# A change to a kernel

A Trainium2 kernel in raw Bass. Each change is traced through the code before it is run; then its result is given, and at the end why.

## The inputs

From the reference program:

~~~python
kernel_name = 'mk_adaln_d2_jaxref_r4_6d61d8'
~~~

The reference program's inputs, by name, type and shape:

~~~text
L0_attn_query: float32 [4, 2048, 256]
L0_attn_Wq: float32 [256, 256]
L0_attn_bq: float32 [256]
L0_attn_Wk: float32 [256, 256]
L0_attn_bk: float32 [256]
L0_attn_Wv: float32 [256, 256]
L0_attn_bv: float32 [256]
L0_attn_Wo: float32 [256, 256]
L0_attn_bo: float32 [256]
L0_attn_proj: float32 [16, 64, 16]
L0_ffn_Wr: float32 [48, 256]
L0_ffn_W1: float32 [48, 4, 256, 256]
L0_ffn_b1: float32 [48, 4, 256]
L0_ffn_W2: float32 [48, 4, 256, 64]
L0_ffn_b2: float32 [48, 4, 64]
L0_c: float32 [4, 256]
L0_wmod: float32 [256, 1536]
L1_attn_A_log: float32 [16, 256]
L1_attn_B: float32 [16, 256]
L1_attn_C: float32 [256, 16]
L1_attn_D: float32 [256]
L1_ffn_W_r: float32 [256, 256]
L1_ffn_W_k: float32 [256, 256]
L1_ffn_W_v: float32 [256, 256]
L1_ffn_mu_r: float32 [256]
L1_ffn_mu_k: float32 [256]
L1_c: float32 [4, 256]
L1_wmod: float32 [256, 1536]
~~~

## The kernel

This version passes the check below. Parts that the changes do not touch are left out, as marked.

~~~python
from contextlib import ExitStack
from itertools import chain, islice
import concourse.bass as bass
from concourse import mybir
F32 = mybir.dt.float32
BF16 = mybir.dt.bfloat16
I32 = mybir.dt.int32
U16 = mybir.dt.uint16
ALU = mybir.AluOpType
ACT = mybir.ActivationFunctionType
AX_X = mybir.AxisListType.X
P = 128
B, N, D = 4, 2048, 256
T = B * N
NT = T // P
TB = N // P
KH = D // P
G = 4
NG = NT // G
BG = TB // G
H, J = 16, 64
DH = D // H
# ... lines 23 to 30 left out
CHUNK = T // CHUNKS
LEVELS = 8
# ... lines 33 to 35 left out
HALF = T // 2
LN_EPS = 1e-05
EPS_FEAT, EPS_DEN = 0.0001, 0.01
NORM = DH ** -0.25
# ... lines 40 to 46 stand in the diff
    def up(self):
        self.n += 1
        return self.n
class Core:
    def __init__(self, nc, stack):
        self.nc, self.stack = nc, stack
        self.dve_step = Steps(self.sem("dve_step"))
        self.pool_step = Steps(self.sem("pool_step"))
    def sem(self, name, stack=None):
        return (stack or self.stack).enter_context(self.nc.semaphore(name))
    def sems(self, name, n, stack=None):
        return [self.sem(f"{name}{i}", stack) for i in range(n)]
    def sbuf(self, name, shape, dtype=F32, stack=None):
        return (stack or self.stack).enter_context(self.nc.sbuf_tensor(name, shape, dtype))
def view(ap, *dims, at=0):
    return bass.AP(ap.tensor, ap.offset + at, [list(ap.ap[0]), *[list(d) for d in dims]])
def everyone(ap):
    return bass.AP(ap.tensor, ap.offset, [[0, P], *[list(d) for d in ap.ap]])
# ... lines 65 to 77 left out
def constants(c):
# ... lines 79 to 82 left out
    c.minus_half = c.sbuf("minus_half", [P, G])
    c.zero = c.sbuf("zero", [P, D])
    c.made = c.sem("constants_made")
# ... lines 86 to 89 left out
    pool.memset(c.head_sum[:, :], 0.5 * NORM * NORM).then_inc(c.made, 1)
    pool.wait_ge(c.made, 1)
    pool.affine_select(out=c.ident[:, :], in_=c.ident[:, :], compare_op=ALU.not_equal, fill=1.0,
                       base=0, pattern=[[-1, P]], channel_multiplier=1)
    pool.affine_select(out=c.head_sum[:, :], in_=c.head_sum[:, :], compare_op=ALU.is_ge, fill=0.0,
                       base=0, pattern=[[-DH, H // KH]], channel_multiplier=1).then_inc(c.made, 1)
    pool.wait_ge(c.made, 2)
    pool.affine_select(out=c.head_sum[:, :], in_=c.head_sum[:, :], compare_op=ALU.is_ge, fill=0.0,
                       base=DH - 1, pattern=[[DH, H // KH]], channel_multiplier=-1).then_inc(c.made, 1)
MADE = 3
def modulation(c, a, mod_dram, stored):
    nc = c.nc
    pe, act, dve, sp = nc.tensor, nc.scalar, nc.vector, nc.sync
    with ExitStack() as st:
        def sb(name, shape):
            return c.sbuf(name, shape, stack=st)
        cs, sg, csT, w, mod, sign, mag = [], [], [], [], [], [], []
        for l in range(2):
            cs.append(sb(f"cond{l}", [B, D]))
# ... lines 109 to 115 stand in the diff
        sigmoid_done, cond_turned, mod_product = c.sem("sigmoid_done", st), c.sems("cond_turned", 2, st), c.sems("mod_product", 2, st)
        mod_step = c.sems("mod_step", 2, st)
        def sp_program():
            for l in range(2):
# ... lines 120 to 126 stand in the diff
                act.wait_ge(ld_cond[l], 16)
                act.activation(sg[l][:, :], cs[l][:, :], ACT.Sigmoid).then_inc(sigmoid_done, 1)
        def pe_program():
            for l in range(2):
                pe.wait_ge(mod_step[l], 1)
                if l == 0:
                    pe.wait_ge(c.made, MADE)
                for k in range(KH):
                    t = pe.transpose(c.ps[4 * l][:, k * B:(k + 1) * B], sg[l][:, k * P:(k + 1) * P], c.ident[0:B, 0:B])
                t.then_inc(cond_turned[l], 1)
            for l in range(2):
                pe.wait_ge(mod_step[l], 2)
# ... lines 139 to 144 left out
        def dve_program():
            for l in range(2):
                dve.wait_ge(sigmoid_done, l + 1)
                dve.wait_ge(ld_cond[l], 16)
                dve.tensor_tensor(sg[l][:, :], cs[l][:, :], sg[l][:, :], ALU.mult).then_inc(mod_step[l], 1)
            for l in range(2):
                dve.wait_ge(cond_turned[l], 1)
                dve.tensor_copy(csT[l][:, :, :].rearrange("p k b -> p (k b)"), c.ps[4 * l][:, 0:KH * B]).then_inc(mod_step[l], 1)
            for l in range(2):
                dve.wait_ge(mod_product[l], 1)
                for n in range(3):
# ... lines 156 to 175 stand in the diff
        act_program()
        pe_program()
# ... lines 178 to 180 left out
        used = [*ld_cond, *ld_wmod, sigmoid_done, *cond_turned, *mod_product, *mod_step]
# ... lines 182 to 193 left out
def mod_rows(sp, dst, mod_dram, section, sem):
    sp.dma_start(dst, everyone(mod_dram[:, section, :])).then_inc(sem, 16)
def mod_columns(sp, dst, mod_dram, section, sem):
    for k in range(KH):
        sp.dma_start(dst[:, k, :], mod_dram[:, section, k * P:(k + 1) * P].rearrange("b p -> p b")).then_inc(sem, 16)
def attention_order():
    order = []
    def steps(name, i, n, ends_open=False):
        for part in range(n):
            order.append((name, part, i))
            if part < n - 1 or not ends_open:
                yield
    def once(name, i):
        order.append((name, 0, i))
    def queries(b, unfinished):
        side = iter(())
# ... lines 210 to 216 stand in the diff
                if t - lag in range(b * TB, b * TB + TB):
                    lagged.append(steps(name, t - lag, n, ends_open))
# ... lines 219 to 221 left out
            if t - 3 >= b * TB and (t - 3) % G == G - 1:
                run(side)
                side = steps("router", (t - 3) // G, 8)
        unfinished.append(side)
    def key_groups(b):
        return chain(*[steps("key", g, 8) for g in range(b * BG, (b + 1) * BG)])
# ... lines 228 to 233 left out
    for b in range(B + 1):
        streams = []
        if b:
            streams.append(queries(b - 1, unfinished))
        if b < B:
            lag = KEY_LAG if b else 0
            streams.append(after(lag, keys[b]))
            streams.append(after(lag or 4, key_features(b)))
        run(in_turn(*streams))
        if b < B:
            ahead = [islice(keys[b + 1], STEPS_AHEAD)] if b + 1 < B else []
            run(in_turn(steps("key_sums", b, 4), *unfinished, *ahead))
        else:
# ... lines 247 to 258 stand in the diff
        def sem(name):
            used.append(c.sem(name, st))
            return used[-1]
        def sems(name, n):
            return [sem(f"{name}{i}") for i in range(n)]
        def sb(name, shape, dtype=F32):
            return c.sbuf(name, shape, dtype, stack=st)
        wq, wk, wv = (sb(f"w{n}T", [P, KH, D]) for n in "qkv")
        wo_b = sb("woT_gated", [P, B, KH, D])
        wr = sb("wrT", [P, KH, EX])
        feat = sb("features", [P, KH, 512])
# ... lines 270 to 284 stand in the diff
            ga_row = c.sbuf("ga_rows", [P, B, D], stack=tmp)
            nats = [c.sbuf(f"nat_{n}", [P, KH, D], stack=tmp) for n in ("Wq", "Wk", "Wv", "Wo", "Wr")]
# ... lines 287 to 291 left out
            def sp_weights():
                with nc.allow_non_contiguous_dma(reason="a few hundred words"):
                    for i, bias in enumerate((a["L0_attn_bq"], a["L0_attn_bk"])):
                        sp.dma_start(bcol[:, i, :], bias.rearrange("(k p) -> p k", p=P)).then_inc(ld_small, 16)
# ... lines 296 to 305 stand in the diff
                sp.wait_ge(blocks_cleared, 1)
                for h in range(H):
                    at = h % (H // KH) * DH
                    sp.dma_start(blocks[h % 2 * J:h % 2 * J + J, h // 2, at:at + DH], a["L0_attn_proj"][h]).then_inc(ld_proj, 16)
# ... lines 310 to 313 left out
            def pe_weights():
                for n in range(5):
                    pe.wait_ge(ld_weight[n], 16 * len(rows[n]))
# ... lines 317 to 353 left out
        xr = sb("x_again", [P, 2, G, D])
        h2 = sb("expert_in", [P, G, D])
        st_ = sb("ln_stats", [P, 2, G, 6])
        mv, mv2 = sb("ln_mean_var", [P, 2, G, 2]), sb("ln2_mean_var", [P, 2, G, 2])
        rs, rs2 = sb("ln_rstd", [P, 2, 2, G]), sb("ln2_rstd", [P, 2, 2, G])
# ... lines 359 to 382 left out
        vsum = view(u[:, 0, 0, 0:1], [1, D])
        ld_x, ld_xr, st_x1 = sems("ld_x", 2), sems("ld_xr", 2), sems("st_x1", 2)
# ... lines 385 to 389 left out
        hT_ready, k_ready, q_ready, v_ready, diag_ready = (sem(n) for n in ("hT_ready", "k_ready", "q_ready", "v_ready", "diag_ready"))
        ek_ready, eq_ready, eT_ready, oT_ready, h2T_ready, lg_ready = (sem(n) for n in ("ek_ready", "eq_ready", "eT_ready", "oT_ready", "h2T_ready", "lg_ready"))
# ... lines 392 to 398 stand in the diff
        for name, part, i in order:
            first_use[name, part, i] = len(emptied)
            if (name, part) == ("key", 0):
                emptied += [(hT_ready, 2 * i + 1), (hT_ready, 2 * i + 2)]
            elif (name, part) == ("key", 1):
                emptied += [(k_ready, 2 * i + 1), (k_ready, 2 * i + 2)]
            elif name == "key" and part in (2, 3):
                emptied += [(q_ready, 2 * i + part - 1)]
            elif name == "key" and part in (4, 5):
                emptied += [(v_ready, 2 * i + part - 3)]
            elif name == "key":
# ... lines 410 to 416 left out
        def work(step, n=0):
            return WORK[(first_use[step] + n) % 2]
        def work_emptied(step, n=0):
            at = first_use[step] + n - 2
# ... lines 421 to 423 left out
        def pool_program():
# ... lines 425 to 432 left out
            for name, part, i in order:
                if name == "norm" or (name, part) == ("key", 4) and i + 1 < NG:
                    g = i if name == "norm" else i + 1
                    pool.wait_ge(ln_aggr, g + 1)
                    rstd_of(mv[:, g % 2], rs[:, g % 2]).then_inc(rstd, 1)
# ... lines 438 to 447 left out
                elif (name, part) == ("query_out", 0):
# ... lines 449 to 451 left out
                    pool.tensor_tensor(ut, ut, es2[:, :, :], ALU.add).then_inc(es_added, 1)
                elif (name, part) == ("query_finish", 0):
                    g = i // G
                    xs = xr[:, g % 2, i % G, :]
                    pool.wait_ge(ld_xr[g % 2], slot_loads(g))
                    pool.tensor_tensor(xs, xs, bo_b[:, i // TB, :], ALU.add).then_inc(biased, 1)
                elif (name, part) == ("router", 0):
                    pool.wait_ge(ln2_aggr, i + 1)
                    rstd_of(mv2[:, i % 2], rs2[:, i % 2]).then_inc(rstd2, 1)
                elif name == "router" and 2 <= part <= 5:
# ... lines 462 to 477 stand in the diff
                    for g in range(2):
                        sp.dma_start(xt[:, g], x_t[:, g * G:g * G + G, :]).then_inc(ld_x[g], 16)
                elif (name, part) == ("key", 1) and i + 2 < NG:
                    sp.wait_ge(x_turned, 2 * i + 2)
                    sp.dma_start(xt[:, s], x_t[:, (i + 2) * G:(i + 2) * G + G, :]).then_inc(ld_x[s], 16)
                elif name == "load_again":
                    if i >= 2:
# ... lines 485 to 499 stand in the diff
                if name == "key":
                    s = i % 2
# ... lines 502 to 518 left out
                    elif part in (4, 5):
                        bank = ps[work(step)]
                        pe.wait_ge(*work_emptied(step))
                        for t in range(2):
                            at = (2 * (part - 4) + t) * P
# ... lines 524 to 527 left out
                    else:
# ... lines 529 to 531 left out
                        for t in range(G):
                            for k in range(KH):
                                at = t * H + k * (H // KH)
# ... lines 535 to 548 left out
                elif name == "key_sums":
# ... lines 550 to 560 left out
                    elif part == 3:
                        pe.wait_ge(sums_dve, 8 * i + 6)
                        pe.wait_ge(sums_act, 5 * i + 2)
                        for t in range(TB):
                            pe.wait_ge(factored, TB * i + t + 1)
                            pe.wait_ge(ek_ready, TB * i + t + 1)
                            for pair in range(NPAIR):
                                at = 64 * (pair % 2)
# ... lines 569 to 575 left out
                        for pair in range(NPAIR):
                            at = 64 * (pair % 2)
# ... lines 578 to 626 left out
                elif (name, part) == ("router", 6):
                    pe.wait_ge(h2_mod, i + 1)
                    for k in range(KH):
                        bank = ps[work(step, k)]
                        pe.wait_ge(*work_emptied(step, k))
                        for t in range(G):
                            m = pe.transpose(bank[:, t * P:t * P + P], h2[:, t, k * P:k * P + P], c.ident[:, :])
                        m.then_inc(h2_turned, 1)
                elif (name, part) == ("router", 7):
# ... lines 636 to 640 left out
                    m.then_inc(logits_mm, 1)
        def act_program():
# ... lines 643 to 653 stand in the diff
                        for k in range(KH):
                            act.wait_ge(x_turned, 2 * i + k + 1)
                            act.activation(hT[:, s, k, :], ps[work(step, k)][:, :], ACT.Identity, bias=sa_col[:, k, b:b + 1],
                                           scale=ca_col[:, k, b:b + 1]).then_inc(hT_ready, 1)
                    elif part == 1:
                        if i >= 2:
                            act.wait_ge(kdash, 8 * (i - 1))
                        for m_ in range(KH):
                            act.wait_ge(proj_mm, 4 * i + m_ + 1)
                            act.activation(kT[:, s, m_, :], ps[work(step, m_)][:, :], ACT.Identity, bias=bcol[:, 1, m_:m_ + 1],
                                           scale=1.0).then_inc(k_ready, 1)
                    elif part in (2, 3):
                        m_, at = part - 2, i % BG * 512
                        if i >= BG:
                            act.wait_ge(qdash, 8 * (i - BG + 1))
                        act.wait_ge(proj_mm, 4 * i + 3 + m_)
                        act.activation(qT[:, m_, at:at + 512], ps[work(step)][:, :], ACT.Identity, bias=bcol[:, 0, m_:m_ + 1],
                                       scale=1.0).then_inc(q_ready, 1)
                    elif part in (6, 7):
                        at = i % BG * G
# ... lines 674 to 681 left out
                elif (name, part) == ("key_sums", 2):
# ... lines 683 to 686 left out
                    act.activation(evs[:, :, 0:DH], ps[FIN][:, 0:D].rearrange("p (h d) -> p h d", h=H), ACT.Copy,
                                   scale=EPS_FEAT).then_inc(sums_act, 1)
# ... lines 689 to 692 left out
                elif (name, part) == ("key_sums", 3):
# ... lines 694 to 696 left out
                    act.activation(es2[:, :, :].rearrange("p h d -> p (h d)"), ps[SUM][:, 0:H * VW], ACT.Copy,
                                   scale=EPS_FEAT).then_inc(sums_act, 1)
# ... lines 699 to 724 left out
        def dve_program():
# ... lines 726 to 750 left out
            for step in order:
# ... lines 752 to 847 left out
                elif (name, part) == ("router", 0):
                    dve.wait_ge(x1_ready, G * i + G)
                    statistics(xr[:, s], st_[:, 1], mv2[:, s]).then_inc(ln2_aggr, 1)
                elif (name, part) == ("router", 1):
# ... lines 852 to 855 left out
                    normalise(xr[:, s], h2, mv2[:, s], rs2[:, s]).then_inc(h2_normed, 1)
                elif (name, part) == ("router", 7):
                    dve.wait_ge(lg_ready, i + 1)
                    dve.tensor_reduce(logit_tops[:, i:i + 1], lg[:, :], AX_X, ALU.max).then_inc(topped, 1)
# ... lines 860 to 864 left out
        for s in range(2):
            sp.wait_ge(st_x1[s], slot_loads(NG - 1))
        sp.wait_ge(st_h2, 16 * NG)
        sp.wait_ge(st_lg, 16 * NG)
        end_stage(c, used)
CONV_CH = 8
CONV_Q = D // 4 // CONV_CH
CONV_PARTS = 5 + 2 * (CONV_Q + 3) + 1
# ... lines 873 to 879 stand in the diff
    ps = c.ps
    SK = S4 * KH
# ... lines 882 to 884 left out
    CH = CONV_CH
    I16 = mybir.dt.int16
    TURN, SEL, HID, LIST, OUT, BACK = 0, 1, (2, 3, 4), 5, 6, 7
    with ExitStack() as st:
        used = []
        def sem(name):
            used.append(c.sem(name, st))
            return used[-1]
        def sems(name, n):
            return [sem(f"{name}{i}") for i in range(n)]
        def sb(name, shape, dtype=F32):
            return c.sbuf(name, shape, dtype, stack=st)
# ... lines 897 to 995 left out
        def pool_program():
# ... lines 997 to 1043 left out
            for part in range(1, CONV_PARTS):
# ... lines 1045 to 1048 left out
                kind, q, half = conv_part(part)
# ... lines 1050 to 1060 left out
                elif half == 0 and q < CONV_Q:
                    chs = chs_of(q)
                    pool.tensor_tensor(outof[:, chs, :], view(a4[:, chs], [1, CH], [0, P + 1]),
                                       view(steps[:, :], [0, CH], [1, P + 1]), ALU.mult).then_inc(exponents, 1)
                elif half == 1 and 1 <= q < CONV_Q + 1:
# ... lines 1066 to 1070 left out
                    pool.wait_ge(step.sem, step.up())
                    pool.tensor_tensor(pw[:, :, 0::2], pw[:, :, 0::2], view(b4[:, chs], [1, CH], [0, P // 2 + 1]), ALU.mult)
                    pool.tensor_tensor(pw[:, :, 1::2], pw[:, :, 1::2], view(minus_b4[:, chs], [1, CH], [0, P // 2]),
                                       ALU.mult).then_inc(signed_powers, 1)
            def fetch(e):
# ... lines 1076 to 1078 left out
                for k in range(CT):
                    pool.indirect_dma_start(
                        out=xg[:, e % NX, k, :], out_offset=None, in_=hrow,
                        in_offset=bass.IndirectOffsetOnAxis(idx[:, e // EG % 2, e % EG, k:k + 1], 0)).then_inc(gathered[e % NX], 16)
            def scatter(e):
# ... lines 1084 to 1091 stand in the diff
                        in_=y[:, e % 3, t, :], in_offset=None, compute_op=ALU.add).then_inc(scattered[e % 2], 16)
            pool.wait_ge(st_weights, 16)
# ... lines 1094 to 1100 left out
        def sp_program():
            for g in range(NGROUP):
                sp.dma_start(expert_logits[:, g, :], logits_dram[g * EG:(g + 1) * EG, :].rearrange("e (k n) -> (e k) n", n=CHUNK)).then_inc(ld_logits[g], 16)
# ... lines 1104 to 1110 left out
            sp.dma_start(into[:, :, :], everyone(a["L1_attn_A_log"])).then_inc(ld_conv, 16)
            sp.dma_start(b1n, b1.rearrange("e s (k m) -> (e s k) m", m=P).rearrange("(i p) m -> p i m", p=P)).then_inc(ld_b1, 16)
            sp.dma_start(b2n, b2.rearrange("e s k -> e (s k)")).then_inc(ld_b2, 16)
            sp.dma_start(kernel_dram.rearrange("(k p) n -> p k n", p=P)[:, :, P:2 * P], zeros[:, :, :]).then_inc(st_zeros, 16)
# ... lines 1115 to 1131 left out
        def pe_program():
# ... lines 1133 to 1151 left out
            def conv_steps(part):
                if not 5 <= part < CONV_PARTS - 1:
                    return
                _, q, half = conv_part(part)
                if 2 <= q < CONV_Q + 2:
                    at = (q - 2) * CH + 4 * half
# ... lines 1158 to 1361 left out
            def chain(m):
                m.then_inc(step.sem, 1)
                dve.wait_ge(step.sem, step.up())
# ... lines 1365 to 1593 left out
        sp_program()
        pe_program()
# ... lines 1596 to 1607 stand in the diff
        used = []
        def sem(name):
            used.append(c.sem(name, st))
            return used[-1]
        def sems(name, n):
            return [sem(f"{name}{i}") for i in range(n)]
        def sb(name, shape, dtype=F32):
            return c.sbuf(name, shape, dtype, stack=st)
        NA = 4
# ... lines 1617 to 1625 stand in the diff
        h3 = sb("h3_by_channel", [P, D, NT])
        with ExitStack() as tmp:
# ... lines 1628 to 1709 stand in the diff
            dve_norm()
        decay = sb("tile_decay", [P, 2, CH, NT])
        taps = sb("toeplitz_reversed", [P, NR, CH, P])
        backward = sb("conv_out", [P, 2, CH // 2, P])
        state = sb("states", [P, 2, CH * NT + 1])
# ... lines 1715 to 1721 left out
        def sp_program():
            for n in range(4 * NQ):
                if n >= NR:
                    sp.wait_ge(conv_mm, n - NR + 1)
                src = bass.AP(kernel_dram.tensor, channel(n) * 2 * P, [[1, P], [2 * P, CH], [1, P]])
                sp.dma_start(taps[:, n % NR], src).then_inc(ld_taps[n % NR], 16)
        def pe_program():
            pe.wait_ge(h3_done, 1)
# ... lines 1730 to 1739 left out
            def convolve(n):
# ... lines 1741 to 1745 left out
                for i in range(CH):
                    half, cols = slice(i % 2 * NT, i % 2 * NT + NT), slice(i // 2 * P, i // 2 * P + P)
                    pe.matmul(bank[half, cols], h3[:, ch + i, :], taps[:, n % NR, i, :], start=(i < 2), stop=False, skip_group_check=True)
                pe.wait_ge(state_ready, q + 1)
                for i in range(CH):
                    half, cols = slice(i % 2 * NT, i % 2 * NT + NT), slice(i // 2 * P, i // 2 * P + P)
# ... lines 1752 to 1808 left out
def channel_mix(c, a, x_all, out, mod1):
    nc = c.nc
    pe, act, dve, pool, sp = nc.tensor, nc.scalar, nc.vector, nc.gpsimd, nc.sync
    ps = c.ps
    out_t = out.rearrange("b (n p) d -> p (b n) d", p=P)
    with ExitStack() as st:
        def sem(name):
            return c.sem(name, st)
        def sb(name, shape, dtype=F32):
            return c.sbuf(name, shape, dtype, stack=st)
# ... lines 1819 to 1821 left out
        gb_row = sb("mix_gate_rows", [P, B, D])
# ... lines 1823 to 1825 left out
        st_, mv, rs = sb("cm_stats", [P, 2, G, 6]), sb("cm_mean_var", [P, 2, G, 2]), sb("cm_rstd", [P, 2, 2, G])
        xn = sb("cm_norm", [P, 2, G, D])
# ... lines 1828 to 1834 left out
        ld_weight = c.sems("ld_cm_weight", 3, st)
        ld_small, st_out = sem("ld_cm_small"), c.sems("st_out", 2, st)
        weight_turned, weight_copied, weights_ready = sem("cm_weight_turned"), sem("cm_weight_copied"), sem("cm_weights_ready")
        aggr, rstd, xn_ready, xn_turned, hT_edge, hT_ready = (sem(n) for n in ("cm_aggr", "cm_rstd", "cm_xn_ready", "cm_xn_turned", "cm_hT_edge", "cm_hT_ready"))
# ... lines 1839 to 1853 left out
        SMALL = 16 * 7
# ... lines 1855 to 1859 left out
        def pe_program():
# ... lines 1861 to 1867 left out
            for name, g in order():
# ... lines 1869 to 1894 left out
                elif name == "values":
                    pe.wait_ge(kact_ready, 2 * g + 2)
                    for pair in range(G // 2):
                        if g:
                            pe.wait_ge(y_ready, 2 * (g - 1) + pair + 1)
                        for t in range(2):
                            at = (2 * pair + t) * P
# ... lines 1902 to 1904 left out
        def act_program():
            act.wait_ge(weights_ready, 1)
            for name, g in order():
                s, b = g % 2, g * G // TB
                if name == "turned":
# ... lines 1910 to 1916 left out
                    for k in range(KH):
                        act.wait_ge(xn_turned, 2 * g + k + 1)
                        act.activation(hT[:, s, k, 1:513], ps[k][:, :], ACT.Identity, bias=sb_col[:, k, b:b + 1],
                                       scale=cb_col[:, k, b:b + 1]).then_inc(hT_ready, 1)
# ... lines 1921 to 2011 left out
        for s in range(2):
            for engine in (pe, act, dve, pool, sp):
                engine.wait_ge(st_out[s], 16 * (NG // 2))
def build(nc, a, out):
# ... lines 2016 to 2041 stand in the diff
        "L0_attn_bo", "L0_attn_proj", "L0_ffn_Wr", "L0_ffn_W1", "L0_ffn_b1", "L0_ffn_W2", "L0_ffn_b2", "L0_c", "L0_wmod",
        "L1_attn_A_log", "L1_attn_B", "L1_attn_C", "L1_attn_D", "L1_ffn_W_r", "L1_ffn_W_k", "L1_ffn_W_v", "L1_ffn_mu_r",
        "L1_ffn_mu_k", "L1_c", "L1_wmod"]
_OUTS = [((B, N, D), "float32")]
# ... lines 2046 to 2061 left out
~~~

## The check

Each version is built for the chip and then run in the instruction-level simulator with its race detector on. The run must end, and the outputs must be finite and agree with the reference within bounds. A version can fail by a data race, a semaphore race, a deadlock, NaN or inf, wrong values, a read of memory that it has not written, or a refusal by the build. The simulator fills memory that was never written with NaN and refuses most reads of bytes that still belong to an earlier tile. The race detector takes semaphore waits and drains, with what follows from them, as order. Queue order serves between TensorE's matmuls and transposes, except in the row-tile case below; on another engine it does not order a compute instruction's write after an earlier compute instruction's read, whatever the distance. It also counts as data races, when nothing orders them, two engines on one PSUM bank and 32-partition quadrant, reads included; two matmuls from different row tiles of one tiling mode into one bank and quadrant; and two Pool instructions in which different Q7 cores both read or both write the same 16 partitions, the cores being counted from each operand's start partition. A wait on an engine's compute instruction covers its earlier compute instructions. Most reads of SBUF or PSUM bytes last written under another tensor's name are refused, padding included.

## Change 1, to the kernel above

~~~diff
--- before.py
+++ after.py
@@ -40,7 +40,7 @@
 RATIO = J ** -0.5
 STEPS_AHEAD = 2
 KEY_LAG = 6
-SA, CA, GA, SB, CB, GB = range(6)
+SA, CA, GA, SB, CB, GB, IGB = range(7)
 class Steps:
     def __init__(self, sem):
         self.sem, self.n = sem, 0
@@ -109,7 +109,7 @@
             sg.append(sb(f"cond_sig{l}", [B, D]))
             csT.append(sb(f"condT{l}", [P, KH, B]))
             w.append(sb(f"wmod{l}", [P, KH, 6 * D]))
-            mod.append(sb(f"mod{l}", [B, 6, D]))
+            mod.append(sb(f"mod{l}", [B, 7, D]))
             sign.append(sb(f"gate_sign{l}", [B, 2, D]))
             mag.append(sb(f"gate_mag{l}", [B, 2, D]))
         ld_cond, ld_wmod = c.sems("ld_cond", 2, st), c.sems("ld_wmod", 2, st)
@@ -120,7 +120,7 @@
                 sp.dma_start(cs[l][:, :], a[f"L{l}_c"]).then_inc(ld_cond[l], 16)
                 sp.dma_start(w[l][:, :, :], a[f"L{l}_wmod"].rearrange("(k p) n -> p k n", p=P)).then_inc(ld_wmod[l], 16)
             for l in range(2):
-                sp.wait_ge(mod_step[l], 6 + l)
+                sp.wait_ge(mod_step[l], 7)
                 sp.dma_start(mod_dram[l], mod[l][:, :, :]).then_inc(stored[l], 16)
         def act_program():
             for l in range(2):
@@ -156,20 +156,23 @@
                     m = dve.tensor_copy(mod[l][:, 2 * n:2 * n + 2, :].rearrange("b s d -> b (s d)"), c.ps[4 * l + 1 + n][0:B, :])
                 m.then_inc(mod_step[l], 1)
                 dve.wait_ge(mod_step[l], 3)
-                gates = mod[l][:, GA::3, :]
+                gates = mod[l][:, GA:IGB:3, :]
                 dve.tensor_scalar(sign[l][:, :, :], gates, 0.0, 2.0, ALU.is_ge, ALU.mult)
                 dve.scalar_tensor_tensor(out=mag[l][:, :, :], in0=gates, scalar=-1.0, in1=gates,
                                          op0=ALU.mult, op1=ALU.max).then_inc(mod_step[l], 1)
                 dve.wait_ge(mod_step[l], 4)
                 dve.tensor_scalar(mag[l][:, :, :], mag[l][:, :, :], 0.25, None, ALU.max)
-                dve.tensor_scalar(mod[l][:, CA::3, :], mod[l][:, CA::3, :], 1.0, None, ALU.add).then_inc(mod_step[l], 1)
+                dve.tensor_scalar(mod[l][:, CA:IGB:3, :], mod[l][:, CA:IGB:3, :], 1.0, None, ALU.add).then_inc(mod_step[l], 1)
                 dve.wait_ge(mod_step[l], 5)
                 for i in range(2):
                     m = dve.scalar_tensor_tensor(out=mod[l][:, GA + 3 * i, :], in0=sign[l][:, i, :], scalar=-1.0,
                                                  in1=mag[l][:, i, :], op0=ALU.add, op1=ALU.mult)
                 m.then_inc(mod_step[l], 1)
-                if l == 1:
-                    dve.wait_ge(mod_step[l], 6)
+                dve.wait_ge(mod_step[l], 6)
+                if l == 0:
+                    dve.reciprocal(mod[l][:, IGB, :], mod[l][:, GB, :]).then_inc(mod_step[l], 1)
+                else:
+                    dve.tensor_copy(mod[l][:, IGB, :], mod[l][:, GB, :])
                     dve.tensor_tensor(mod[l][:, SA, :], mod[l][:, SA, :], mod[l][:, GA, :], ALU.mult)
                     dve.tensor_tensor(mod[l][:, CA, :], mod[l][:, CA, :], mod[l][:, GA, :], ALU.mult).then_inc(mod_step[l], 1)
         sp_program()
@@ -210,7 +213,7 @@
         for t in range(b * TB, b * TB + TB + 3):
             lagged = []
             if t < b * TB + TB:
-                if t % G == 0:
+                if t % G == 2:
                     once("load_again", t // G)
                 lagged.append(steps("query_exp", t, 2, True))
             for lag, name, n, ends_open in ((1, "query_turn", 2, False), (2, "query_out", 2, True), (3, "query_finish", 2, True)):
@@ -247,12 +250,12 @@
             run(in_turn(*unfinished))
         unfinished.clear()
     return order
-def attention(c, a, x, x1_dram, hrow, logits_dram, logit_tops, mod_dram, acc, acc_cleared):
+def attention(c, a, x, hrow, logits_dram, logit_tops, mod_dram, acc):
     nc = c.nc
     pe, act, dve, pool, sp = nc.tensor, nc.scalar, nc.vector, nc.gpsimd, nc.sync
     ps = c.ps
     x_t = x.rearrange("b (n p) d -> p (b n) d", p=P)
-    x1_t = x1_dram.rearrange("(n p) d -> p n d", p=P)
+    acc_t = acc.rearrange("(n p) d -> p n d", p=P)
     hrow_t = hrow.rearrange("(n p) d -> p n d", p=P)
     with ExitStack() as st:
         used = []
@@ -270,15 +273,19 @@
         bcol = sb("bias_columns", [P, 2, KH])
         bv_row = sb("bv_row", [P, D])
         bo_b = sb("bo_gated", [P, B, D])
-        cb_row = sb("cb_rows", [P, B, D])
-        sb_row = sb("sb_rows", [P, B, D])
+        cb_row = sb("cb_rows", [P, 2, D])
+        sb_row = sb("sb_rows", [P, 2, D])
+        igb_row = sb("inverse_gate_rows", [P, 2, D])
         ca_col = sb("ca_columns", [P, KH, B])
         sa_col = sb("sa_columns", [P, KH, B])
         ld_small, ld_proj = sem("ld_attn_small"), sem("ld_proj")
-        ld_weight = sems("ld_attn_weight", 5)
+        ld_weight, ld_rows = sems("ld_attn_weight", 5), sems("ld_expert_rows", 2)
         blocks_cleared, weight_turned, weight_copied = sem("blocks_cleared"), sem("weight_turned"), sem("weight_copied")
         proj_turned, weights_ready = sem("proj_turned"), sem("weights_ready")
-        SMALL = 16 * (2 + 2 + 3 + 4)
+        SMALL = 16 * (2 + 2 + 1 + 4)
+        def expert_rows(b):
+            for dst, section in ((cb_row, CB), (sb_row, SB), (igb_row, IGB)):
+                sp.dma_start(dst[:, b % 2, :], everyone(mod_dram[b, section, :])).then_inc(ld_rows[b % 2], 16)
         with ExitStack() as tmp:
             wo = c.sbuf("woT", [P, KH, D], stack=tmp)
             bo_row = c.sbuf("bo_row", [P, D], stack=tmp)
@@ -296,10 +303,10 @@
                     sp.dma_start(bv_row[:, :], everyone(a["L0_attn_bv"])).then_inc(ld_small, 16)
                     sp.dma_start(bo_row[:, :], everyone(a["L0_attn_bo"])).then_inc(ld_small, 16)
                     mod_rows(sp, ga_row[:, :, :], mod_dram, GA, ld_small)
-                    mod_rows(sp, cb_row[:, :, :], mod_dram, CB, ld_small)
-                    mod_rows(sp, sb_row[:, :, :], mod_dram, SB, ld_small)
                     mod_columns(sp, ca_col, mod_dram, CA, ld_small)
                     mod_columns(sp, sa_col, mod_dram, SA, ld_small)
+                for b in range(2):
+                    expert_rows(b)
                 for n in range(5):
                     for i, (r, count) in enumerate(rows[n]):
                         sp.dma_start(nats[n][0:count, i, :], sources[n][r:r + count, :]).then_inc(ld_weight[n], 16)
@@ -392,7 +399,7 @@
         ln_aggr, ln2_aggr, rstd, rstd2, normed, h2_normed = (sem(n) for n in ("ln_aggr", "ln2_aggr", "rstd", "rstd2", "normed", "h2_normed"))
         ktop, ksub, qtop, qsub, u_ready, o_ready, x1_ready = (sem(n) for n in ("key_top", "key_less_top", "query_top", "query_less_top", "u_ready", "o_ready", "x1_ready"))
         squares, es_added, biased, h2_mod = sem("squares"), sem("es_added"), sem("biased"), sem("h2_modulated")
-        topped = sem("logits_topped")
+        topped, x1_scaled = sem("logits_topped"), sem("x1_scaled")
         QF, KF, SUM, FIN, WORK = (0, 1), (2, 3), 4, 5, (7, 6)
         order = attention_order()
         first_use, emptied = {}, []
@@ -462,16 +469,22 @@
                     b = i // BG
                     if part == 2:
                         pool.wait_ge(h2_normed, i + 1)
+                        pool.wait_ge(ld_rows[b % 2], 48 * (b // 2 + 1))
                     scales, shifts = (((0, 1), ()), ((2,), (0,)), ((3,), (1,)), ((), (2, 3)))[part - 2]
                     for t in scales:
-                        pool.tensor_tensor(h2[:, t, :], h2[:, t, :], cb_row[:, b, :], ALU.mult).then_inc(step.sem, 1)
+                        pool.tensor_tensor(h2[:, t, :], h2[:, t, :], cb_row[:, b % 2, :], ALU.mult).then_inc(step.sem, 1)
                         scaled[t] = step.up()
                     for t in shifts:
                         pool.wait_ge(step.sem, scaled[t])
-                        m = pool.tensor_tensor(h2[:, t, :], h2[:, t, :], sb_row[:, b, :], ALU.add)
+                        m = pool.tensor_tensor(h2[:, t, :], h2[:, t, :], sb_row[:, b % 2, :], ALU.add)
                     if part == 5:
                         m.then_inc(h2_mod, 1)
+                    if part == (2 if i < NG - 1 else 5):
+                        pool.tensor_tensor(xr[:, i % 2], xr[:, i % 2], view(igb_row[:, b % 2, :], [0, G], [1, D]), ALU.mult).then_inc(x1_scaled, 1)
         def sp_program():
+            def first_sums(i):
+                sp.wait_ge(x1_scaled, i + 1)
+                sp.dma_start(acc_t[:, i * G:i * G + G, :], xr[:, i % 2]).then_inc(st_x1[i % 2], 16)
             for name, part, i in order:
                 s = i % 2
                 if name == "first_loads":
@@ -485,15 +498,18 @@
                         sp.wait_ge(st_x1[s], slot_loads(i - 2))
                         sp.wait_ge(h2_normed, i - 1)
                     sp.dma_start(xr[:, s], x_t[:, i * G:i * G + G, :]).then_inc(ld_xr[s], 16)
-                elif (name, part) == ("router", 0):
-                    sp.wait_ge(x1_ready, G * i + G)
-                    sp.dma_start(x1_t[:, i * G:i * G + G, :], xr[:, s]).then_inc(st_x1[s], 16)
+                elif (name, part) == ("router", 2) and i < NG - 1:
+                    first_sums(i)
                 elif (name, part) == ("router", 6):
                     sp.wait_ge(h2_mod, i + 1)
                     sp.dma_start(hrow_t[:, i * G:i * G + G, 0:D], h2[:, :, :]).then_inc(st_h2, 16)
                 elif (name, part) == ("router", 7):
                     sp.wait_ge(lg_ready, i + 1)
                     sp.dma_start(logits_dram[:, i * 512:i * 512 + 512], lg[:, :]).then_inc(st_lg, 16)
+                    if i == NG - 1:
+                        first_sums(i)
+                    if i % BG == BG - 1 and i // BG + 2 < B:
+                        expert_rows(i // BG + 2)
         def pe_program():
             for step in order:
                 name, part, i = step
@@ -643,11 +659,7 @@
             for step in order:
                 name, part, i = step
                 s, b = i % 2, i // BG
-                if name == "first_loads":
-                    act.wait_ge(ld_x[1], 16)
-                    act.wait_ge(c.made, MADE)
-                    act.dma_start(acc.rearrange("(p n) d -> p n d", p=P), view(c.zero[:, :], [0, NT], [1, D])).then_inc(acc_cleared, 16)
-                elif name == "key":
+                if name == "key":
                     if part == 0:
                         if i >= 2:
                             act.wait_ge(v_mm, 2 * (i - 1))
@@ -873,7 +885,7 @@
 CUTS = 2 * LEVELS
 HOT = 8
 PIECES = NT // HOT
-def experts(c, a, logits_dram, logit_tops, hrow, acc, idx_dram, acc_cleared, conv, kernel_dram):
+def experts(c, a, logits_dram, logit_tops, hrow, acc, idx_dram, conv, kernel_dram):
     nc = c.nc
     pe, act, dve, pool, sp = nc.tensor, nc.scalar, nc.vector, nc.gpsimd, nc.sync
     W1, b1, W2, b2 = (a[f"L0_ffn_{n}"] for n in ("W1", "b1", "W2", "b2"))
@@ -1084,8 +1096,6 @@
                 pool.wait_ge(y_ready, e + 1)
                 if e:
                     pool.wait_ge(scattered[(e - 1) % 2], scatters(e - 1))
-                else:
-                    pool.wait_ge(acc_cleared, 16)
                 for t in range(CT):
                     pool.indirect_dma_start(
                         out=acc, out_offset=bass.IndirectOffsetOnAxis(idx[:, e // EG % 2, e % EG, t:t + 1], 0),
@@ -1596,12 +1606,11 @@
         act_program()
         dve_program()
         end_stage(c, used)
-def mixer(c, x_all, x1_dram, acc, kernel_dram, conv, mod_dram):
+def mixer(c, x_all, acc, kernel_dram, conv, mod_dram):
     nc = c.nc
     pe, act, dve, pool, sp = nc.tensor, nc.scalar, nc.vector, nc.gpsimd, nc.sync
     ps = c.ps
     MC = D // 4
-    x1_t = x1_dram.rearrange("(n p) d -> p n d", p=P)
     acc_t = acc.rearrange("(n p) d -> p n d", p=P)
     mod0, mod1 = mod_dram
     with ExitStack() as st:
@@ -1617,9 +1626,9 @@
         CH = 8
         NR = 4
         NQ = MC // CH
-        ld_rows, ld_x, ld_acc, ld_taps = sem("ld_mix_rows"), sems("ld_mix_x", NA), sems("ld_mix_acc", NA), sems("ld_taps", NR)
-        gated, summed, aggr, shifts, normal, half_scaled, h3_part = (
-            sem(n) for n in ("gated", "x_summed", "mix_aggr", "mix_shifts", "mix_normal", "half_scaled", "h3_part"))
+        ld_gate, ld_scale, ld_acc, ld_taps = sems("ld_mix_gate", B), sems("ld_mix_scale", B), sems("ld_mix_acc", NG), sems("ld_taps", NR)
+        gated, aggr, rstd, shifts, normal, half_scaled, h3_part = (
+            sem(n) for n in ("gated", "mix_aggr", "mix_rstd", "mix_shifts", "mix_normal", "half_scaled", "h3_part"))
         h3_done, cleared = sem("h3_done"), sem("banks_cleared")
         states_mm, scanned, state_ready, conv_mm, conv_out, conv_turned, conv_added = (
             sem(n) for n in ("states_mm", "scanned", "state_ready", "conv_mm", "conv_out", "conv_turned", "conv_added"))
@@ -1628,82 +1637,87 @@
             def tb(name, shape, dtype=F32):
                 return c.sbuf(name, shape, dtype, stack=tmp)
             gb_row, ca_row, sa_row = (tb(f"mix_{n}", [P, B, D]) for n in ("gb", "ca", "sa"))
-            at = tb("expert_sums", [P, NA, G, D])
-            st_, mv, rs = tb("mix_stats", [P, 2, G, 6]), tb("mix_mean_var", [P, 2, G, 2]), tb("mix_rstd", [P, 2, 2, G])
+            at = tb("mix_normal", [P, NA, G, D])
+            U = 2 * G
+            NU = NT // U
+            st_, mv, rs = tb("mix_stats", [P, U, 6]), tb("mix_mean_var", [P, 2, U, 2]), tb("mix_rstd", [P, 2, 3, U])
+            minus_half = tb("mix_minus_half", [P, U])
             def sp_norm():
-                mod_rows(sp, gb_row[:, :, :], mod0, GB, ld_rows)
-                mod_rows(sp, ca_row[:, :, :], mod1, CA, ld_rows)
-                mod_rows(sp, sa_row[:, :, :], mod1, SA, ld_rows)
                 for g in range(NG):
-                    if g >= NA:
-                        sp.wait_ge(h3_part, g - NA + 1)
-                    sp.dma_start(x_all[:, g * G:g * G + G, :], x1_t[:, g * G:g * G + G, :]).then_inc(ld_x[g % NA], 16)
-                    sp.dma_start(at[:, g % NA], acc_t[:, g * G:g * G + G, :]).then_inc(ld_acc[g % NA], 16)
+                    b = g // BG
+                    if g % BG == 0:
+                        sp.dma_start(gb_row[:, b, :], everyone(mod0[b, GB, :])).then_inc(ld_gate[b], 16)
+                    sp.dma_start(x_all[:, g * G:g * G + G, :], acc_t[:, g * G:g * G + G, :]).then_inc(ld_acc[g], 16)
+                    if g % BG == 0:
+                        sp.dma_start(ca_row[:, b, :], everyone(mod1[b, CA, :])).then_inc(ld_scale[b], 16)
+                        sp.dma_start(sa_row[:, b, :], everyone(mod1[b, SA, :])).then_inc(ld_scale[b], 16)
                 sp.wait_ge(h3_done, 1)
+            def scale(engine, g):
+                xn = at[:, g % NA]
+                return engine.tensor_tensor(xn, xn, view(ca_row[:, g // BG, :], [0, G], [1, D]), ALU.mult)
             def pool_norm():
-                step = c.pool_step
-                def chain(m):
-                    m.then_inc(step.sem, 1)
-                    pool.wait_ge(step.sem, step.up())
-                pool.wait_ge(ld_rows, 48)
-                for g in range(NG + 2):
-                    if g < NG:
-                        loads = 16 * (g // NA + 1)
-                        pool.wait_ge(ld_x[g % NA], loads)
-                        pool.wait_ge(ld_acc[g % NA], loads)
-                        pool.tensor_tensor(at[:, g % NA], at[:, g % NA], view(gb_row[:, g * G // TB, :], [0, G], [1, D]),
-                                           ALU.mult).then_inc(gated, 1)
-                    if g >= 2:
-                        b, xn, half = (g - 2) * G // TB, at[:, (g - 2) % NA], G // 2
-                        pool.wait_ge(normal, g - 1)
-                        pool.tensor_tensor(xn[:, half:G], xn[:, half:G], view(ca_row[:, b, :], [0, half], [1, D]),
-                                           ALU.mult).then_inc(half_scaled, 1)
-                    if 1 <= g <= NG:
-                        s = (g - 1) % 2
-                        pool.wait_ge(aggr, g)
-                        chain(pool.tensor_scalar(rs[:, s, 0, :], mv[:, s, :, 1], LN_EPS, None, ALU.add))
-                        chain(pool.tensor_tensor(rs[:, s, 1, :], rs[:, s, 0, :], c.minus_half[:, :], ALU.pow))
-                        chain(pool.tensor_tensor(rs[:, s, 0, :], rs[:, s, 1, :], mv[:, s, :, 0], ALU.mult))
-                        pool.tensor_scalar(rs[:, s, 0, :], rs[:, s, 0, :], -1.0, None, ALU.mult).then_inc(shifts, 1)
+                pool.memset(minus_half[:, :], -0.5).then_inc(c.pool_step.sem, 1)
+                pool.wait_ge(c.pool_step.sem, c.pool_step.up())
+                for u in range(-1, NU + 1):
+                    for g in (2 * u + 2, 2 * u + 3):
+                        if g < NG:
+                            tiles = x_all[:, g * G:g * G + G, :]
+                            pool.wait_ge(ld_gate[g // BG], 16)
+                            pool.wait_ge(ld_acc[g], 16)
+                            pool.tensor_tensor(tiles, tiles, view(gb_row[:, g // BG, :], [0, G], [1, D]), ALU.mult).then_inc(gated, 1)
+                    if 0 <= u < NU:
+                        pool.wait_ge(aggr, u + 1)
+                        pool.tensor_tensor(rs[:, u % 2, 1, :], rs[:, u % 2, 0, :], minus_half[:, :], ALU.pow).then_inc(rstd, 1)
+                    if u >= 1:
+                        pool.wait_ge(normal, 2 * u)
+                        pool.wait_ge(ld_scale[(2 * u - 1) // BG], 32)
+                        scale(pool, 2 * u - 1).then_inc(half_scaled, 1)
                 pool.wait_ge(h3_done, 1)
             def act_norm():
                 for g in range(NG):
-                    s, xn = g % 2, at[:, g % NA]
-                    act.wait_ge(summed, g + 1)
-                    act.wait_ge(shifts, g + 1)
+                    u, at0 = g // 2, g % 2 * G
+                    act.wait_ge(shifts, u + 1)
+                    if g >= NA:
+                        act.wait_ge(h3_part, g - NA + 1)
                     for t in range(G):
-                        m = act.activation(xn[:, t, :], x_all[:, g * G + t, :], ACT.Identity, bias=rs[:, s, 0, t:t + 1], scale=rs[:, s, 1, t:t + 1])
+                        m = act.activation(at[:, g % NA, t, :], x_all[:, g * G + t, :], ACT.Identity, bias=rs[:, u % 2, 2, at0 + t:at0 + t + 1],
+                                           scale=rs[:, u % 2, 1, at0 + t:at0 + t + 1])
                     m.then_inc(normal, 1)
                 act.wait_ge(h3_done, 1)
             def dve_norm():
                 step = c.dve_step
-                dve.wait_ge(ld_rows, 48)
-                for g in range(1, NG + 2):
-                    if g <= NG:
-                        n = g - 1
-                        s, tiles = n % 2, slice(n * G, n * G + G)
-                        dve.wait_ge(gated, n + 1)
-                        dve.tensor_tensor(x_all[:, tiles, :], x_all[:, tiles, :], at[:, n % NA], ALU.add).then_inc(summed, 1)
-                        dve.wait_ge(summed, n + 1)
-                        for t in range(G):
-                            m = dve.bn_stats(st_[:, s, t, :], x_all[:, n * G + t, :])
-                        m.then_inc(step.sem, 1)
-                        dve.wait_ge(step.sem, step.up())
-                        if n >= 2:
-                            dve.wait_ge(normal, n - 1)
-                        for t in range(G):
-                            m = dve.bn_aggr(mv[:, s, t, :], st_[:, s, t, :])
-                        m.then_inc(aggr, 1)
-                    if g >= 2:
-                        n = g - 2
-                        b, xn, half = n * G // TB, at[:, n % NA], G // 2
-                        dve.wait_ge(normal, n + 1)
-                        dve.tensor_tensor(xn[:, 0:half], xn[:, 0:half], view(ca_row[:, b, :], [0, half], [1, D]), ALU.mult).then_inc(step.sem, 1)
-                        dve.wait_ge(step.sem, step.up())
-                        dve.wait_ge(half_scaled, n + 1)
-                        m = dve.tensor_tensor(view(h3[:, :, :], [1, G], [NT, D], at=n * G), xn,
-                                              view(sa_row[:, b, :], [0, G], [1, D]), ALU.add)
-                        m.then_inc(h3_part if n < NG - 1 else h3_done, 1)
+                def chain(m):
+                    m.then_inc(step.sem, 1)
+                    dve.wait_ge(step.sem, step.up())
+                def shift(g):
+                    m = dve.tensor_tensor(view(h3[:, :, :], [1, G], [NT, D], at=g * G), at[:, g % NA],
+                                          view(sa_row[:, g // BG, :], [0, G], [1, D]), ALU.add)
+                    m.then_inc(h3_part if g < NG - 1 else h3_done, 1)
+                for u in range(NU + 1):
+                    if u < NU:
+                        for t in range(U):
+                            if t % G == 0:
+                                dve.wait_ge(gated, 2 * u + t // G + 1)
+                            m = dve.bn_stats(st_[:, t, :], x_all[:, u * U + t, :])
+                        chain(m)
+                        if u >= 2:
+                            dve.wait_ge(normal, 2 * (u - 1))
+                        for t in range(U):
+                            m = dve.bn_aggr(mv[:, u % 2, t, :], st_[:, t, :])
+                        chain(m)
+                        dve.tensor_scalar(rs[:, u % 2, 0, :], mv[:, u % 2, :, 1], LN_EPS, None, ALU.add).then_inc(aggr, 1)
+                    if u:
+                        dve.wait_ge(ld_scale[(u - 1) * 2 // BG], 32)
+                        dve.wait_ge(normal, 2 * u - 1)
+                        chain(scale(dve, 2 * u - 2))
+                        shift(2 * u - 2)
+                    if u < NU:
+                        dve.wait_ge(rstd, u + 1)
+                        dve.scalar_tensor_tensor(out=rs[:, u % 2, 2, :], in0=mv[:, u % 2, :, 0], scalar=-1.0, in1=rs[:, u % 2, 1, :],
+                                                 op0=ALU.mult, op1=ALU.mult).then_inc(shifts, 1)
+                    if u:
+                        dve.wait_ge(half_scaled, u)
+                        shift(2 * u - 1)
             sp_norm()
             pool_norm()
             act_norm()
@@ -2016,26 +2030,25 @@
     with ExitStack() as stack:
         c = Core(nc, stack)
         c.ps = [stack.enter_context(nc.psum_tensor(f"ps{i}", [P, 512], F32)) for i in range(8)]
-        x1_dram = nc.dram_tensor("x1_dram", (T, D), F32).ap()
         hrow = nc.dram_tensor("hrow", (T, ROW), F32).ap()
         logits_dram = nc.dram_tensor("logits_dram", (EX, T), F32).ap()
-        mod_dram = [nc.dram_tensor(f"mod{i}_dram", (B, 6, D), F32).ap() for i in range(2)]
+        mod_dram = [nc.dram_tensor(f"mod{i}_dram", (B, 7, D), F32).ap() for i in range(2)]
         acc = nc.dram_tensor("acc", (T, D), F32).ap()
         idx_dram = nc.dram_tensor("idx_dram", (EX // EG, EG, CAP), I32).ap()
         kernel_dram = nc.dram_tensor("kernel_dram", (D, 2 * P), F32).ap()
-        acc_cleared, mods_stored = c.sem("acc_cleared"), c.sems("mod_stored", 2)
+        mods_stored = c.sems("mod_stored", 2)
         constants(c)
         modulation(c, a, mod_dram, mods_stored)
         lists = ExitStack()
         logit_tops = lists.enter_context(nc.sbuf_tensor("logit_tops", [EX, NG], F32, side="right"))
-        attention(c, a, a["L0_attn_query"], x1_dram, hrow, logits_dram, logit_tops, mod_dram[0], acc, acc_cleared)
+        attention(c, a, a["L0_attn_query"], hrow, logits_dram, logit_tops, mod_dram[0], acc)
         keep = stack.enter_context(ExitStack())
         conv = {name: c.sbuf(name, shape, stack=keep) for name, shape in (
             ("into", [P, NS, D]), ("outof", [P, D // 4, P + 1]), ("tile_power", [P, D // 4]))}
-        experts(c, a, logits_dram, logit_tops, hrow, acc, idx_dram, acc_cleared, conv, kernel_dram)
+        experts(c, a, logits_dram, logit_tops, hrow, acc, idx_dram, conv, kernel_dram)
         lists.close()
         x_all = stack.enter_context(nc.sbuf_tensor("x_all", [P, NT, D], F32, side="right"))
-        mixer(c, x_all, x1_dram, acc, kernel_dram, conv, mod_dram)
+        mixer(c, x_all, acc, kernel_dram, conv, mod_dram)
         keep.close()
         channel_mix(c, a, x_all, out, mod_dram[1])
 _INS = ["L0_attn_query", "L0_attn_Wq", "L0_attn_bq", "L0_attn_Wk", "L0_attn_bk", "L0_attn_Wv", "L0_attn_bv", "L0_attn_Wo",
~~~

### Trace

1. Hunks in order.
- `IGB` = 6 is added; `mod{l}` and `mod{i}_dram` go to 7 sections.
- SP waits `mod_step[l]` for 7; gate slices gain the bound `IGB`; DVE writes section 6.
- `load_again` moves from `t % G == 0` to `== 2`.
- Attention loses `x1_dram`; `cb_row` and `sb_row` shrink to 2 slots; `igb_row`, `ld_rows`, `x1_scaled`, `expert_rows` and `first_sums` are new; SMALL changes.
- Pool scales `xr` in place; SP stores it into `acc`.
- The ACT clear of `acc` and both uses of `acc_cleared` go.
- The mixer loads `acc` into `x_all`, gates it on Pool and normalises in units of 8 tiles, with new `rs`, `mv`, `st_`, `minus_half` and semaphores.

2. Modulation. `GA:IGB:3` is 2:6:3, sections 2 and 5; `CA:IGB:3` gives 1 and 4. Neither touches the unwritten section 6. For l=0 the counts are 1 to 6 as before, then `reciprocal` makes 7. For l=1 `tensor_copy` carries no increment, but the CA product behind it on DVE makes 7, and a wait covers earlier instructions. Both read GA or GB after `wait_ge(mod_step[l], 6)`. Section 6 is written before the store on both paths. The divisor cannot be zero: magnitude is at least 0.25 and sign minus 1 is ±1.

3. Does SMALL match? `bcol` 2, `bv_row` and `bo_row` 2, `ga_row` 1, two `mod_columns` of KH=2 make 4: nine loads, as written. The moved rows carry `ld_rows`, three loads, 48 per batch. Space in attention: 4096+4096 B become 3 × 2048 B, a drop.

4. Row slots. Batches 0 and 1 load at the start. After group 3, `(router, 7)` calls `expert_rows(2)` into slot 0; group 7 loads batch 3 into slot 1. Could slot 0 still be read? SP passed `h2_mod` 4 at router 6, incremented by Pool's last add of group 3; the `cb_row` products and the `igb_row` product of part 2 lie before it on Pool. Group 8 waits 48·(2//2+1)=96. A premature meeting of the 48 threshold is excluded, since the second trio is issued after Pool passed 48. Groups 11 and 15 issue nothing, as i//4+2 is 4 and 5.

5. In-place scaling of `xr`. Pool multiplies after `h2_normed` i+1, and DVE's `normalise` and the earlier `statistics` are the readers of x1, so the LayerNorm sees unscaled data. For i=15 the product stands at part 5, after `h2_mod`, and SP's `first_sums` at router 7, after it in the order. Each `x1_scaled` count i+1 therefore has its producer at or before the SP position. The operand `view(..., [0, G], [1, D])` is SBUF, fp32, start partition 0, legal on Pool.

6. Can `load_again` wait for a store not yet issued? For i it needs `st_x1` of i-2, now issued at `(router, 2)` of i-2. That router is created at the end of t=4(i-2)+6=4i-2. The load stands at the start of t=4i+2, with rounds 4i-1, 4i and 4i+1 between. The loop body advancing `side` is in lines 219 to 221, left out. The old placement at t=4i needed part 0 after the single round 4i-1, so a round advances at least one part; three rounds give parts 0, 1, 2. Across a batch, `unfinished` is run out before the next queries start, so group 4b+3 is complete. The count closes even at the slowest rate.

7. Is the load early enough? First use of group g is `query_finish` at tile 4g, t=4g+3; the load is at 4g+2. For group 3, t=14 is still below TB=16. The rewrite of slot s follows `st_x1`, which follows `x1_scaled`, hence Pool's write. All 16 groups load once and both slots end at 8 stores, matching `slot_loads(NG - 1)`.

8. Removal of the clear. ACT drops `ld_x[1]` and `c.made`; the printed ACT operands in attention are columns and biases loaded elsewhere, not constants. `acc` is written by `first_sums`, and SP waits on both `st_x1` before `end_stage`, as it does for `st_h2`, which the experts' gather of `hrow` depends on identically. The body of `end_stage` is left out. The first scatter thus has the same order as the gathers. Rows agree: `acc_t` and `hrow_t` share the `(n p)` mapping.

9. Arithmetic: `acc` = x1/gb plus expert sums; times gb that is x1 + gb·sums. With |gb| ≥ 0.25 only fp32 rounding differs, and routing inputs are untouched.

10. Mixer counts, NU=8. Pool u=-1 gates groups 0 and 1; u=0 gates 2, 3 and waits `aggr` 1; u=1 gates 4, 5, waits `aggr` 2, `normal` 2, scales group 1; u=8 waits `normal` 16, scales 15, `half_scaled` 8. DVE u=0 needs `gated` 1 and 2, then `rstd` 1, then `shifts` 1. DVE u=4 needs `normal` 6, then 7 for group 6 (ACT needs `shifts` 4 and `h3_part` 3; six are done), `rstd` 5, `half_scaled` 4 (ACT group 7 needs `h3_part` 4; seven are done). DVE u=8 needs `normal` 15 and `half_scaled` 8, and shift 15 raises `h3_done`. No circle.

11. Reuse in the mixer. `st_` is now single: `chain(m)` after `bn_aggr` closes the DVE read before the next `bn_stats`. Is `mv[:, u%2]` rewritten before the `scalar_tensor_tensor` of u-2 has read it? DVE queue order is not enough, but DVE waits `normal` 2(u-1); ACT's group 2u-3 waited `shifts` u-1, raised by that instruction. The same wait frees `rs` rows 1 and 2 from ACT; Pool inherits it through `aggr` u+1. Row 0's reader, the `pow`, was met by `rstd`. Slot g%4 of `at` is freed by `h3_part` g-3, after `half_scaled` for odd groups.

12. Reads. ACT reads `x_all` after `shifts`, which follows DVE's `gated` waits. `minus_half` is memset then waited on `pool_step`. `ld_gate` 16, `ld_acc` 16 and `ld_scale` 32 each match their loads. Groups 2u-2 and 2u-1 share a batch, so one `ld_scale` wait serves `sa_row` for both. Tensor and semaphore both named `mix_rstd` parallels `cm_rstd` in the channel mix, which builds.

13. Forecast: no fault stands. The riskiest new access is the in-place product on `xr` with its later refill. It closes through `h2_normed`, `x1_scaled` and `sp.wait_ge(st_x1[s], slot_loads(i - 2))`. What remains open is the unprinted round body and stage end, neither of which points to a failure. The version should pass.

Verdict before the run: it passes the check (chance of passing: 88 in 100).

### Result

The version passed the check. It also gave the right result on a Trainium2 chip.

## Why change 1 passed

A near version deadlocked:

~~~text
DeadlockException: Deadlock detected!
simulate(): machine quiescent with 43 timeline(s) still parked — deadlock:
  core 0 I-1530: parked on SemWait { wait: SyncWait { sync_type: semaphore, id: 147, ant_name: Some("o_turned"), wait_mode: sem_ge_imm, wait_value: Some(10), wait_reg: None }, receive_overhead_ns: 4 }
  core 0 I-281: parked on SemWait { wait: SyncWait { sync_type: semaphore, id: 134, ant_name: Some("st_x10"), wait_mode: sem_ge_imm, wait_value: Some(16), wait_reg: None }, receive_overhead_ns: 0 }
[cut]
~~~

From that version to this one:

~~~diff
--- before.py
+++ after.py
@@ -214,5 +214,5 @@
             lagged = []
             if t < b * TB + TB:
-                if t % G == 0:
+                if t % G == 2:
                     once("load_again", t // G)
                 lagged.append(steps("query_exp", t, 2, True))
@@ -480,6 +480,10 @@
                     if part == 5:
                         m.then_inc(h2_mod, 1)
+                    if part == (2 if i < NG - 1 else 5):
                         pool.tensor_tensor(xr[:, i % 2], xr[:, i % 2], view(igb_row[:, b % 2, :], [0, G], [1, D]), ALU.mult).then_inc(x1_scaled, 1)
         def sp_program():
+            def first_sums(i):
+                sp.wait_ge(x1_scaled, i + 1)
+                sp.dma_start(acc_t[:, i * G:i * G + G, :], xr[:, i % 2]).then_inc(st_x1[i % 2], 16)
             for name, part, i in order:
                 s = i % 2
@@ -495,4 +499,6 @@
                         sp.wait_ge(h2_normed, i - 1)
                     sp.dma_start(xr[:, s], x_t[:, i * G:i * G + G, :]).then_inc(ld_xr[s], 16)
+                elif (name, part) == ("router", 2) and i < NG - 1:
+                    first_sums(i)
                 elif (name, part) == ("router", 6):
                     sp.wait_ge(h2_mod, i + 1)
@@ -501,6 +507,6 @@
                     sp.wait_ge(lg_ready, i + 1)
                     sp.dma_start(logits_dram[:, i * 512:i * 512 + 512], lg[:, :]).then_inc(st_lg, 16)
-                    sp.wait_ge(x1_scaled, i + 1)
-                    sp.dma_start(acc_t[:, i * G:i * G + G, :], xr[:, s]).then_inc(st_x1[s], 16)
+                    if i == NG - 1:
+                        first_sums(i)
                     if i % BG == BG - 1 and i // BG + 2 < B:
                         expert_rows(i // BG + 2)
~~~

The weakest place is the two-slot `xr` ring on SP. `load_again` for group i waits `sp.wait_ge(st_x1[s], slot_loads(i - 2))`, and the store that raises `st_x1` is issued by SP itself. The rule comes from the code: a wait on a queue for a DMA that the same queue issues can be met only if that queue issues the needed DMA earlier.

The near version breaks it. Its store stood under `("router", 7)` and its load at `t % G == 0`. The router of group 0 is created at t = 6, and `load_again` of group 2 comes at the start of t = 8, after the single round t = 7. Part 7 of the router therefore comes later in the order. SP stops first, at `st_x10` >= 16, exactly the value printed. The wait on `o_turned` >= 10 is likely a consequence, since `xr` of group 2 never arrives.

The passing version closes the gap from both sides. Pool scales at part 2, `first_sums(i)` is issued at `("router", 2)`, and `if t % G == 2` moves the load to t = 10. Rounds 7, 8 and 9 give parts 0, 1 and 2 if each advances one part; the lines that advance `side` are left out. Group 15 keeps its store at part 7, which is harmless because no later load waits for it. Either move alone was not run.

The trace in hindsight. The forecast was right. Step 6 decided it: it asked whether the load can wait for a store not yet issued, and counted one round for the old placement against three for the new. The near version's deadlock on `st_x10` confirms that this was the tight spot. Step 6 rested on the left-out lines that advance `side`, and step 8 on the left-out body of `end_stage`, for the order of the stores before the first scatter. The passing run settles both doubts for this schedule, and it bears out the arithmetic of step 9 and the mixer counts of step 10.

To carry over. When a store that frees a ring slot moves later in a queue's static order, place it against the refill on the same queue that waits for it, and count the rounds between them for the first reused slot.
